# A change to a kernel

A Trainium2 kernel in raw Bass. Each change is traced through the code before it is run; then its result is given, and at the end why.

## The inputs

The reference program's inputs, by name, type and shape:

~~~text
L0_attn_x: float32 [1, 2048, 512]
L0_attn_w_qkv: float32 [512, 1536]
L0_attn_w_out: float32 [512, 512]
L0_attn_q_gain: float32 [16]
L0_ffn_gate_w: float32 [512, 8]
L0_ffn_w_gate: float32 [8, 512, 352]
L0_ffn_w_up: float32 [8, 512, 352]
L0_ffn_w_down: float32 [8, 352, 512]
L0_ffn_sw_gate: float32 [512, 704]
L0_ffn_sw_up: float32 [512, 704]
L0_ffn_sw_down: float32 [704, 512]
~~~

## The kernel

This version passes the check below. Parts that the changes do not touch are left out, as marked.

~~~python
from contextlib import ExitStack
import numpy as np
import concourse.bass as bass
import concourse.mybir as mybir
F32 = mybir.dt.float32
F32R = mybir.dt.float32r
BF16 = mybir.dt.bfloat16
I32 = mybir.dt.int32
U32 = mybir.dt.uint32
ALU = mybir.AluOpType
ACT = mybir.ActivationFunctionType
AX = mybir.AxisListType.X
P = 128
T, D = 2048, 512
NT, KC = T // P, D // P
HEADS, HD = 16, 32
HG = 4
NG = HEADS // HG
CH = 512
NC, TPC = T // CH, CH // P
E, TOPK, FH, FS = 8, 2, 352, 704
MAX_TILES = TOPK * T // P + E - 1
# ... lines 23 to 26 left out
STEP_AT = [0, 4, 12, 24, 40]
# ... lines 28 to 46 left out
         [0, 1, 2, 3, 5, 6, 4, 7, 11, 13, 12, 8, 10, 9, 14, 15]]
DIRECT = {0, 1, 2, 3, 4, 12, 16, 23, 24, 33, 37, 38, 39}
DIRECT_LAST = {0, 1, 2, 3, 5, 12, 13, 22, 24, 31, 32, 33, 38}
ADDING = [i for i in range(NC) if any(n not in DIRECT for n in range(STEP_AT[i], STEP_AT[i + 1]))]
# ... lines 51 to 62 stand in the diff
def first_added(g, i):
    return min(n for n in range(STEP_AT[i], STEP_AT[i + 1]) if n not in direct_of(g))
def work_at(table, slot, g):
    at, at_first = table
    if g == 0:
        for (c, part), n in at_first.items():
            if n == slot:
                yield 0, c, part
    else:
        for (c, part), n in at.items():
            if n == slot:
                yield g, c, part
    if g + 1 < NG:
        for (c, part), n in at.items():
            if n == slot - SLOTS:
                yield g + 1, c, part
PROJECT, NORMALISE, ROTATE = (PROJECT_AT, PROJECT_FIRST), (NORMALISE_AT, NORMALISE_FIRST), (ROTATE_AT, ROTATE_FIRST)
TURN, STACK = (TURN_AT, TURN_FIRST), (STACK_AT, STACK_FIRST)
def step_of(slot):
    i = max(n for n in range(NC) if STEP_AT[n] <= slot)
    return i, ORDER[i][slot - STEP_AT[i]]
def slot_of_key(i, j):
# ... lines 85 to 91 stand in the diff
            return ctx.enter_context(nc.semaphore(name))
        BASE = -(-nc.sbuf_base // 32) * 32
        TOP = 229344
        def at(name, offset, shape, dt):
            size = int(np.prod(shape[1:])) * (2 if dt == BF16 else 4)
            assert BASE + offset + size <= TOP, (name, offset, size)
# ... lines 98 to 111 stand in the diff
        qk = [qk_even, qk_odd]
        squares = at("squares", 180224, [P, 2, TPC, HG, HD], F32)
        squares_third = at("squares_third", 69632, [P, 2, TPC, HG, HD], F32)
        squares_second = at("squares_second", 196608, [P, 2, TPC, HG, HD], F32)
        rope_prod = at("rope_prod", 207360, [P, 2, 2, TPC, HG // 2, HD // 2], F32)
        wqkv_raw = at("wqkv_raw", 129024, [P, KC, 3 * P], F32)
# ... lines 118 to 121 left out
        cos = at("cos", 202752, [P, NC, TPC, HD // 2], F32)
        sin = at("sin", 204800, [P, NC, TPC, HD // 2], F32)
        ident = at("ident", 209408, [P, P], F32)
# ... lines 125 to 129 left out
        shift = at("shift", 210176, [P, HEADS // 2], F32)
        sq_sum = at("sq_sum", 210208, [P, 2, TPC, HG], F32)
        inv_norm = at("inv_norm", 210464, [P, 2, TPC, HG], F32)
        newton = at("newton", 210592, [P, 2, TPC, HG], F32)
        shift_now = at("shift_now", 212128, [P, 2], F32)
        inv_col = at("inv_col", 210720, [P, CH // 32], F32)
        scores = ctx.enter_context(nc.psum_tensor("scores", [P, 2, 2, CH], F32))
        bank = [ctx.enter_context(nc.psum_tensor(f"bank{n}", [P, CH], F32)) for n in range(4)]
        y_ps, sums_ps, qkv_ps, turn_ps = bank
        y_dram = nc.dram_tensor("y_scratch", [NG, P, T], F32, kind="Internal").ap()
        turn_dram = nc.dram_tensor("turn_scratch", [NC, 2, 2, P, CH], F32, kind="Internal").ap()
# ... lines 141 to 148 stand in the diff
        normed = sem("normed")
        q_products, k_products, q_roped, k_roped = sem("q_products"), sem("k_products"), sem("q_roped"), sem("k_roped")
        turned, turn_high, turn_low = sem("turned"), sem("turn_high"), sem("turn_low")
        turn_stored = [sem(f"turn_stored{n}") for n in range(2)]
# ... lines 153 to 159 left out
        x1T_h = at("x1T_h", 0, [P, KC, T], F32R)
        x1T_l = at("x1T_l", 32768, [P, KC, T], F32R)
        x1 = at("x1", 65536, [P, NT, D], F32)
        x_res = at("x_res", 193536, [P, 4, D], F32)
        rows = at("rows", 106496, [P, 4, D], F32)
        y_raw = at("y_raw", 114688, [P, 4, NG, P], F32)
        wo_l = at("wo_l", 122880, [P, NG, D], F32R)
        gw_raw = at("gw_raw", 131072, [P, KC, E], F32)
        gw_split = at("gw_split", 131200, [P, KC, 2 * E], F32R)
        part = at("part", 201728, [2 * E, 2, CH], F32)
        wo_raw = at("wo_raw", 176128, [P, NG, D], F32)
        wo_h = at("wo_h", 185344, [P, NG, D], F32R)
        y_h = at("y_h", 98304, [P, 2, NG, P], F32R)
        y_l = at("y_l", 102400, [P, 2, NG, P], F32R)
        y_first = [at(f"y_first{n}", 8192 * (n // 2) + 4096 + 2048 * (n % 2), [P, NG, P], F32) for n in range(TPC)]
        x_first = [at(f"x_first{n}", 16384 + 8192 * (n // 2) + 4096 + 2048 * (n % 2), [P, D], F32) for n in range(TPC)]
        GATE, UP, DOWN = 0, 2 * KC * FH, 4 * KC * FH
# ... lines 177 to 346 left out
        def load_x_row(sp, t):
            sp.dma_start(x_of(t), x_rows[t * P:(t + 1) * P, :]).then_inc(x_row_loaded[t % 8], 16)
        def load_piece(sp, lot, piece):
# ... lines 350 to 356 left out
            to, n = raw[:, start:], src.shape[1]
            if piece < 2:
                sp.dma_start(to[:, 0:KC * n].rearrange("p (k n) -> p k n", k=KC), src.rearrange("(k p) n -> p k n", p=P)).then_inc(ffn_loaded[piece], 16)
            else:
                sp.dma_start(to[:, 0:2 * D].rearrange("p (k n) -> p k n", k=2), src[0:2 * P].rearrange("(k p) n -> p k n", p=P)).then_inc(ffn_loaded[piece], 16)
                p0 = MIXED if lot == 0 else 0
                sp.dma_start(to[p0:p0 + src.shape[0] - 2 * P, 2 * D:3 * D], src[2 * P:]).then_inc(ffn_loaded[piece], 16)
        def tail_sync(sp):
            for n in range(2):
                sp.wait_ge(y_stored[n], 16 * NC * NG // 2)
            sp.wait_ge(y_ready, NC * NG)
            for t in range(TPC, 2 * TPC):
                load_x_row(sp, t)
            for t in range(2 * TPC, NT):
# ... lines 371 to 373 left out
                if t == 2 * TPC:
                    sp.wait_ge(sums_done, len(ADDING) * NG)
                    sp.wait_ge(wo_low, NG + 1)
# ... lines 377 to 412 left out
        def tail_tensor(pe):
            pe.wait_ge(wo_high, NG + 1)
            pe.wait_ge(wo_low, NG + 1)
            for t in range(NT):
# ... lines 417 to 420 left out
                for m, (ys, ws) in enumerate(((y_h, wo_h), (y_l, wo_h), (y_h, wo_l))):
                    for g in range(NG):
                        mm = nc.tensor.matmul(z_ps[t % 4], ys[:, t % 2, g, :], ws[:, g, :],
                                              start=(m == 0 and g == 0), stop=(m == 2 and g == NG - 1))
                mm.then_inc(projected, 1)
# ... lines 426 to 453 left out
        def pe_tile(pe, j, half, odd):
# ... lines 455 to 473 left out
            if has_last(j):
# ... lines 475 to 477 left out
                for k, (k0, kn) in enumerate(HC):
                    mm = nc.tensor.transpose(ht_ps[0:kn, k * P:(k + 1) * P], hidden[:, k0:k0 + kn], ident[:])
                mm.then_inc(hid_turned, 1)
# ... lines 481 to 487 left out
        def pe_tile_down(pe, j):
# ... lines 489 to 497 left out
            for m, (hs, low) in enumerate(((ht_h, 0), (ht_l, 0), (ht_h, 1))):
                for k, (k0, kn) in enumerate(HC):
                    mm = nc.tensor.matmul(out_tile[:], hs[0:kn, k, :], moving(slot_before, DOWN + (low * 3 + k) * D, D, kn),
                                          start=(m == 0 and k == 0), stop=(m == 2 and k == 2))
            mm.then_inc(tile_done, 1)
        def xt_of(i):
            return (xt_second_h, xt_second_l) if isinstance(i, int) and i == 1 else (xt_h, xt_l)
        def tile_product(to, slot, first, j):
            high, low_part = xt_of(j)
            for m, (xs, low) in enumerate(((high, 0), (low_part, 0), (high, 1))):
                for k in range(KC):
                    mm = nc.tensor.matmul(to[:, 0:FH], xs[:, k, :], moving(slot, first + (low * KC + k) * FH, FH),
                                          start=(m == 0 and k == 0), stop=(m == 2 and k == KC - 1))
            return mm
        def turn_x_tile(pe, i, half, odd):
# ... lines 513 to 521 left out
            for k in range(KC):
                mm = nc.tensor.transpose(xt_ps[:, k * P:(k + 1) * P], (x_second if second else x_tile[odd])[:, k * P:(k + 1) * P], ident[:])
            mm.then_inc(xs_turned, 1)
        def pe_turn_x1(pe, s):
# ... lines 526 to 528 left out
            for k in range(KC):
                mm = nc.tensor.transpose(x1T_ps[s % 2][:, k * P:(k + 1) * P], x1[:, s, k * P:(k + 1) * P], ident[:])
            mm.then_inc(x1_turned, 1)
        def pe_parts(pe, c):
# ... lines 533 to 536 left out
            for m, xs in enumerate((x1T_h, x1T_l)):
                for k in range(KC):
                    mm = nc.tensor.matmul(part_ps[0:2 * E, :], gw_split[:, k, :], xs[:, k, c * CH:(c + 1) * CH],
                                          start=(m == 0 and k == 0), stop=(m == 1 and k == KC - 1))
            mm.then_inc(part_done, 1)
        def pe_logits(pe, c):
            pe.wait_ge(part_copied, c + 1)
            for tt in range(TPC):
                t = TPC * c + tt
                mm = nc.tensor.transpose(logits_ps[:, 2 * E * t:2 * E * (t + 1)], part[:, c % 2, tt * P:(tt + 1) * P], ident[0:2 * E, 0:2 * E])
            mm.then_inc(logits_done, 1)
        def act_copy_parts(act, c):
# ... lines 549 to 551 left out
            nc.scalar.copy(part[:, c % 2], part_ps[0:2 * E, :]).then_inc(part_copied, 1)
        def moving(slot, first, n, rows_=P):
            return ffn_w[0:rows_, bass.ds(slot, 1), first:first + n].rearrange("p a n -> p (a n)")
        def pe_shared(pe, half):
# ... lines 556 to 559 left out
            for c in range(NC + 1):
                for hc, (p0, p1) in enumerate(shared_chunks(half)):
                    b = half * NC + c
                    if c < NC:
# ... lines 564 to 566 left out
                        for which in range(1 if p0 else 2):
                            if half == 1 and c == 0 and hc == 0:
                                pe.wait_ge(ffn_low, PIECES * (lot - 1) + which + 1)
                            for m, (xs, low) in enumerate(((x1T_h, 0), (x1T_l, 0), (x1T_h, 1))):
                                for k in range(KC):
                                    mm = nc.tensor.matmul(scores[:, which, n % 2, :], stationary(half, slot, which, low, k, hc),
                                                          xs[:, k, c * CH:(c + 1) * CH],
                                                          start=(m == 0 and k == 0), stop=(m == 2 and k == KC - 1))
                            mm.then_inc(gated, 2 if p0 else 1)
# ... lines 576 to 586 left out
                    if half == 1 and hc == 0 and c == 1:
                        pe.wait_ge(tile_copied, MAX_TILES)
# ... lines 589 to 605 left out
        def pe_shared_down(pe, half, slot, c, tt, parts):
# ... lines 607 to 612 left out
            for k in parts:
                k0, k1 = shared_chunks(half)[k]
                for m, (hs, low) in enumerate(((hid_h, 0), (hid_l, 0), (hid_h, 1))):
                    mm = nc.tensor.matmul(bank[n % 2][:], hs[k0:k1, k, tt * P:(tt + 1) * P], shared_down(half, slot, low, k),
                                          start=(m == 0 and k == 0), stop=(m == 2 and k == 2))
            if parts[-1] == 2:
                mm.then_inc(down_done, 1)
# ... lines 620 to 629 left out
        def act_split_y(act, t):
            act.wait_ge(y_loaded[t % 4], 16 * (t // 4 + 1))
            if t == 0:
                act.wait_ge(scores_ready, 2 * SLOTS * NG)
            if t >= 2:
                act.wait_ge(projected, t - 1)
            nc.scalar.copy(y_h[:, t % 2], y_of(t)).then_inc(y_high, 1)
        def tail_scalar(act):
            for t in range(NT + 2):
# ... lines 639 to 643 left out
                if t in LOT0_HIGH_AT:
                    piece = LOT0_HIGH_AT.index(t)
                    act.wait_ge(ffn_loaded[piece], 16 if piece < 2 else 32)
                    if piece == 0:
                        act.wait_ge(pv_done, SLOTS * NG)
# ... lines 649 to 665 left out
        def act_split_x(act, i, odd):
# ... lines 667 to 673 left out
            nc.scalar.copy(xt_of(i)[0][:], xt_ps.rearrange("p (k n) -> p k n", k=KC)).then_inc(xt_high, 1)
            if not isinstance(i, int) or i + 2 < MAX_TILES:
                act.dma_start(x_tile[odd][:], xs_dram[bass.ds((i + 2) * P, P), :]).then_inc(xs_loaded[odd], 16)
        def act_tile(act, j, half, odd):
# ... lines 678 to 682 left out
            if has_last(j):
# ... lines 684 to 687 left out
                nc.scalar.copy(ht_h[0:FH - 2 * P, 2], ht_ps[0:FH - 2 * P, 2 * P:3 * P]).then_inc(ht_high, 1)
            if has_next(j):
                act_split_x(act, j + 1, 1 - odd)
            if has_last(j):
# ... lines 692 to 694 left out
                nc.scalar.copy(y_tile[:, 1 - odd], out_tile[:]).then_inc(tile_copied, 1)
# ... lines 696 to 705 left out
        def act_shared(act, half):
            for c in range(NC):
                b = half * NC + c
                for hc, (p0, p1) in enumerate(shared_chunks(half)):
# ... lines 710 to 713 left out
                    if half == 1 and n == 3 * NC:
                        act.wait_ge(ht_low, MAX_TILES)
                        for i in range(2):
                            act.wait_ge(ys_stored[i], 16 * ((MAX_TILES + 1 - i) // 2))
                    nc.scalar.activation(silu[p0:p1, n % 2], scores[0:p1 - p0, 0, n % 2, :], ACT.Silu).then_inc(silu_done, 1)
# ... lines 719 to 723 left out
                    nc.scalar.copy(hid_h[p0:p1, hc], silu[p0:p1, n % 2]).then_inc(hid_high, 1)
# ... lines 725 to 771 left out
        def tail_vector(dve):
# ... lines 773 to 799 left out
            for i in range(TPC // 2, TPC):
                t = NT - TPC + i
                dve.wait_ge(last_powered, 1 if i < TPC - 1 else 2)
                nc.vector.tensor_scalar(x1[:, t], x1[:, t], moments[:, i, 0:1], last_rstd[:, i:i + 1],
                                        ALU.subtract, ALU.mult).then_inc(last_ready, 1)
# ... lines 805 to 815 left out
        def last_deviations(dve, tt):
# ... lines 817 to 823 left out
            part = slice(tiles[0], tiles[-1] + 1)
            nc.vector.tensor_scalar(last_var[:, part], moments[:, part, 1], LN_EPS, None, ALU.add).then_inc(last_steps, 1)
        def pool_last(pool, n):
            part = slice(0, TPC - 1) if n == 0 else slice(TPC - 1, TPC)
# ... lines 828 to 831 left out
        def dve_split_x(dve, i):
            dve.wait_ge(xt_high, i + 1)
            high, low = xt_of(i)
            nc.vector.tensor_tensor(low[:], xt_ps.rearrange("p (k n) -> p k n", k=KC), high[:].bitcast(F32),
                                    ALU.subtract).then_inc(xt_low, 1)
        def dve_tile(dve, j, half, odd):
            if has_last(j):
# ... lines 839 to 841 left out
                nc.vector.tensor_tensor(ht_l[0:FH - 2 * P, 2], ht_ps[0:FH - 2 * P, 2 * P:3 * P],
                                        ht_h[0:FH - 2 * P, 2].bitcast(F32), ALU.subtract).then_inc(ht_low, 1)
# ... lines 844 to 858 left out
        def dve_x1T(dve, s):
            dve.wait_ge(x1T_high, s + 1)
            nc.vector.tensor_tensor(x1T_l[:, :, s * P:(s + 1) * P],
                                    x1T_ps[s % 2].rearrange("p (k n) -> p k n", k=KC),
                                    x1T_h[:, :, s * P:(s + 1) * P].bitcast(F32), ALU.subtract).then_inc(x1T_low, 1)
        def dve_shared(dve, half):
            for c in range(NC):
                b = half * NC + c
                for hc, (p0, p1) in enumerate(shared_chunks(half)):
# ... lines 868 to 870 left out
                    nc.vector.tensor_tensor(silu[p0:p1, n % 2], silu[p0:p1, n % 2], scores[p0:p1, 0 if p0 else 1, n % 2, :], ALU.mult).then_inc(product_done, 1)
# ... lines 872 to 875 left out
                    nc.vector.tensor_tensor(hid_l[p0:p1, hc], silu[p0:p1, n % 2], hid_h[p0:p1, hc].bitcast(F32), ALU.subtract).then_inc(hid_low, 1)
# ... lines 877 to 1033 left out
        def pool_split_wo(pool, piece):
            if piece == 0:
                pool.wait_ge(wo_loaded, 32)
                for which in range(2):
                    pool.wait_ge(turn_stored[which], 32 * NC * NG)
# ... lines 1039 to 1046 left out
            nc.gpsimd.tensor_tensor(low, raw_part, high.bitcast(F32), ALU.subtract).then_inc(wo_low, 1)
        def tail_gpsimd(pool):
            for t in range(NT):
# ... lines 1050 to 1052 left out
                nc.gpsimd.tensor_tensor(y_l[:, t % 2], y_of(t), y_h[:, t % 2].bitcast(F32), ALU.subtract).then_inc(y_low, 1)
# ... lines 1054 to 1062 left out
            pool.wait_ge(zero_filled, 16 * MAX_TILES)
# ... lines 1064 to 1081 left out
            for lot in range(2, LOTS):
                if lot >= 3:
                    pool.wait_ge(tile_done, pool.value_load(start_int[0:1, lot - 2:lot - 1], min_val=1, max_val=MAX_TILES + 1))
                for piece in range(PIECES):
                    split_piece(pool, lot, piece)
            pool.wait_ge(tile_done, MAX_TILES + 1)
            for i in range(2):
                pool.wait_ge(ys_stored[i], 16 * ((MAX_TILES + 1 - i) // 2))
# ... lines 1090 to 1101 left out
        x_rows = x.rearrange("b s d -> (b s) d")
        block = ctx.enter_context(nc.Block())
        def later(g):
            return not isinstance(g, int) or g > 0
        def sums_before(g, i):
            return len(ADDING) * g + ADDING.index(i)
        def has_following(g):
            return not isinstance(g, int) or g + 1 < NG
        def each_group(engine, group):
            for g in range(NG):
                group(g)
        def added(g, slot):
            return (SLOTS - len(DIRECT) - len(ADDING)) * g + sum(n not in direct_of(g) and not is_first(g, n) for n in range(slot + 1))
        def is_first(g, slot):
# ... lines 1116 to 1139 stand in the diff
                if part == 0:
                    sp.wait_ge(zero_made, 1)
                sp.dma_start(rows.rearrange("r d -> (r d)").rearrange("(p m n) -> p m n", p=P, n=P),
                             zeros[:].unsqueeze(1).broadcast_to([P, D // P, P])).then_inc(zero_filled, 16)
            def store_turned(g, c, which):
# ... lines 1145 to 1147 left out
                sp.wait_ge(turn_low, n + 1)
                sp.dma_start(turn_dram[c, which, 1], turned_l[:, which].bitcast(F32)).then_inc(turn_stored[which], 16)
            def stack(g, c, which):
                C = NC * g + c
                stacked, to = ((q_stacked, q_stack[:, c % 2]), (k_stacked, k_stack[:, :, c * CH:(c + 1) * CH]))[which]
# ... lines 1153 to 1161 left out
                for s, part in enumerate(parts):
                    sp.dma_start(to[s * HD:(s + 1) * HD].bitcast(F32),
                                 turn_dram[c, which, part].rearrange("(h d) n -> d h n", d=HD)).then_inc(stacked, 16)
# ... lines 1165 to 1168 left out
            def group(g):
                for slot in range(SLOTS):
# ... lines 1171 to 1179 left out
                    if slot == LOAD_W_AT:
# ... lines 1181 to 1183 left out
                        else:
# ... lines 1185 to 1187 left out
                            sp.dma_start(wo_raw[:], w_out.rearrange("(g p) n -> p g n", p=P)).then_inc(wo_loaded, 16)
                            sp.dma_start(gw_raw[:], gate_w.rearrange("(k p) n -> p k n", p=P)).then_inc(wo_loaded, 16)
# ... lines 1190 to 1193 left out
                if not has_following(g):
                    sp.wait_ge(pv_done, SLOTS * NG)
# ... lines 1196 to 1200 left out
            for kind, n in OPENING:
                if kind == "t":
# ... lines 1203 to 1205 left out
            for g in range(NG):
                group(g)
            tail_sync(sp)
        def pe_project(g, c, tt):
# ... lines 1210 to 1217 stand in the diff
            tok = slice((TPC * c + tt) * P, (TPC * c + tt + 1) * P)
            for m, (xs, ws) in enumerate(((xT_h, wqkv_h), (xT_l, wqkv_h), (xT_h, wqkv_l))):
# ... lines 1220 to 1243 stand in the diff
                nc.tensor.wait_ge(k_roped, 2 * (C + 1))
            if later(g) or c or which:
                nc.tensor.wait_ge(turn_low, 2 * C + which)
            for tt in range(TPC):
                mm = nc.tensor.transpose(turn_ps[:, tt * P:(tt + 1) * P],
                                         qk[c % 2][:, which, tt].rearrange("p h d -> p (h d)"), ident[:])
            mm.then_inc(turned, 1)
        def pe_scores(g, slot):
# ... lines 1252 to 1255 left out
            if slot == first_diagonal(i):
                nc.tensor.wait_ge(k_stacked, 48 * (NC * g + i + 1))
            lo = max(0, (j - TPC * i) * P)
            for p in range(2):
# ... lines 1260 to 1267 stand in the diff
                    mm = nc.tensor.matmul(scores[:, p, hh, lo:CH], k_stack[0:3 * HD, h, j * P:(j + 1) * P],
                                          q_stack[0:3 * HD, i % 2, h, lo:CH], start=True, stop=not by_product)
                    if by_product:
                        mm = nc.tensor.matmul(scores[:, p, hh, lo:lo + P], ident_b[:], mask_b[:],
                                              start=False, stop=True)
                mm.then_inc(scores_ready, 1)
# ... lines 1274 to 1283 left out
        def pool_mask(g, slot):
# ... lines 1285 to 1288 left out
            nc.gpsimd.affine_select(out=block, in_=block, compare_op=ALU.is_ge, fill=0.0, base=0,
                                    pattern=[[0, HG], [1, P]], channel_multiplier=-1).then_inc(masked, 1)
        def pe_values(g, slot):
            i, j = step_of(slot)
            n, step = SLOTS * g + slot, NC * g + i
            if i in ADDING and slot == STEP_AT[i + 1] - 1:
                pe_sums(g, i)
            wait_exponents(nc.tensor, g, slot)
            if slot == STEP_AT[i] and (later(g) or i):
# ... lines 1298 to 1300 left out
            if slot in direct_of(g):
                first = min(direct_of(g) & set(range(STEP_AT[i], STEP_AT[i + 1]))) == slot
                if first and (later(g) or i):
                    nc.tensor.wait_ge(sums_read, step)
                for h in range(HG):
                    nc.tensor.matmul(sums_ps[HD * h:HD * (h + 1), lo:CH], ones[:], exponents(g, slot)[:, h, lo:CH],
                                     start=first, stop=(slot == last))
            for h in range(HG):
                mm = nc.tensor.matmul(y_ps[HD * h:HD * (h + 1), lo:CH],
                                      v_sb[:, j, HD * h:HD * (h + 1)], exponents(g, slot)[:, h, lo:CH],
                                      start=(slot == STEP_AT[i]), stop=(slot == last))
            mm.then_inc(pv_done, 1)
        def pe_sums(g, i):
            nc.tensor.wait_ge(sum_dve, added(g, STEP_AT[i + 1] - 1))
            for h in range(HG):
                mm = nc.tensor.matmul(sums_ps[HD * h:HD * (h + 1), :], ones[:], key_sum[:, h, :],
                                      start=False, stop=(STEP_AT[i + 1] - 1 not in direct_of(g)))
            mm.then_inc(sums_done, 1)
        @block.tensor
# ... lines 1320 to 1328 stand in the diff
            def group(g):
                for slot in range(SLOTS):
                    pe_scores(g, slot)
                    for work in work_at(PROJECT, slot, g):
# ... lines 1333 to 1341 stand in the diff
            pe_values(NG - 1, SLOTS - 1)
            tail_tensor(pe)
# ... lines 1344 to 1351 stand in the diff
            nc.scalar.wait_ge(qkv_done, n + 1)
            if tt == 0 and (later(g) or c >= 2):
                nc.scalar.wait_ge(turned, 2 * (C - 1))
# ... lines 1355 to 1368 stand in the diff
            if later(g) or c:
                nc.scalar.wait_ge(turn_stored[which], 32 * C)
            nc.scalar.copy(turned_h[:, which], turn_ps[:]).then_inc(turn_high, 1)
        def act_copy_y(g, i):
            step = NC * g + i
            nc.scalar.wait_ge(pv_done, SLOTS * g + STEP_AT[i + 1])
            if later(g) or i >= 2:
                nc.scalar.wait_ge(y_stored[i % 2], 16 * (NC // 2 * g + i // 2))
            elif i == 0:
                nc.scalar.wait_ge(norm_steps, 13 + 1)
            nc.scalar.copy(y_norm[:, i % 2, :], y_ps[:]).then_inc(y_copied, 1)
        def act_exp(g, slot):
# ... lines 1381 to 1397 stand in the diff
                nc.scalar.activation(exponents(g, slot)[:, 2 * p:2 * p + 2, lo:CH], scores[:, p, :, lo:CH], ACT.Exp,
# ... lines 1399 to 1405 stand in the diff
                    act_copy_qkv(0, n // TPC, n % TPC)
                else:
                    act_turn_high(0, n // 2, n % 2)
            def group(g):
                if not later(g):
# ... lines 1411 to 1413 left out
                nc.scalar.copy(shift_now[:], shift[:, bass.ds(2 * g, 2)]).then_inc(shift_copied, 1)
                act.wait_ge(shift_copied, g + 1)
                for slot in range(SLOTS):
                    act_exp(g, slot)
                    if slot in STEP_AT and (slot or later(g)):
# ... lines 1419 to 1424 left out
                    if not later(g):
                        for t in LATE_X_AT.get(slot, []):
                            act_x_high(t)
            each_group(act, group)
            act_split_y(act, 0)
            act_copy_y(NG - 1, NC - 1)
# ... lines 1431 to 1441 stand in the diff
                if do == 0:
                    nc.vector.tensor_scalar(out.bitcast(I32), arg.bitcast(I32), 1, None, ALU.arith_shift_right).then_inc(ready, 1)
                else:
# ... lines 1445 to 1457 left out
        def dve_norms(g, c, inside=None):
            C = NC * g + c
            nc.vector.wait_ge(qkv_copied, 4 * (C + 1))
# ... lines 1461 to 1464 left out
            if later(g) or c:
# ... lines 1466 to 1470 left out
        def dve_rotate(g, c):
            C = NC * g + c
            nc.vector.wait_ge(inv_normed, C + 1)
            rows = qk[c % 2][:].rearrange("p w t h d -> p (w t h) d")
            nc.vector.tensor_tensor(rows, rows, inv_norm[:].rearrange("p w t h -> p (w t h)").unsqueeze(2)
                                    .broadcast_to([P, 2 * TPC * HG, HD]), ALU.mult).then_inc(normed, 1)
            rotate(nc.vector, 0, C, c, q_products, q_roped)
        def rotate(engine, which, C, c, products, done):
# ... lines 1479 to 1488 left out
            engine.tensor_tensor(first, first, prod[:, 0], ALU.subtract).then_inc(done, 1)
            engine.tensor_tensor(second, second, prod[:, 1], ALU.add).then_inc(done, 1)
        def dve_turn_low(g, c, which):
            n = 2 * (NC * g + c) + which
            nc.vector.wait_ge(turn_high, n + 1)
            nc.vector.tensor_tensor(turned_l[:, which], turn_ps[:], turned_h[:, which].bitcast(F32),
                                    ALU.subtract).then_inc(turn_low, 1)
# ... lines 1496 to 1522 left out
        def dve_shift(dve):
            dve.wait_ge(tables_loaded, 16 * (3))
# ... lines 1525 to 1529 left out
            nc.vector.tensor_tensor(shift[:], pairs[:, :, 0], pairs[:, :, 1], ALU.max).then_inc(shift_steps, 1)
            dve.wait_ge(shift_steps, 3)
            nc.vector.tensor_scalar(shift[:], shift[:], EXP_SAFE, 0.0, ALU.subtract, ALU.max).then_inc(shift_steps, 1)
            dve.wait_ge(shift_steps, 4)
            nc.vector.tensor_scalar(shift[:], shift[:], -1.0, None, ALU.mult).then_inc(shift_steps, 1)
        @block.vector
        def _(dve):
            for kind, n in OPENING_LOW:
                if kind == "x":
# ... lines 1539 to 1544 stand in the diff
                    dve_norms(0, n)
                elif kind == "rotate":
                    dve_rotate(0, n)
                else:
                    dve_turn_low(0, n // 2, n % 2)
            def group(g):
                for slot in range(SLOTS):
                    for work in work_at(TURN, slot, g):
                        dve_turn_low(*work)
                    if not later(g):
                        for t in LATE_X_AT.get(slot, []):
                            dve_x_low(t)
                    if slot in STEP_AT and (slot or later(g)):
# ... lines 1558 to 1568 left out
            dve_outputs(NG - 1, NC - 1)
            tail_vector(dve)
        def pool_split_w(g):
            nc.gpsimd.wait_ge(w_high, g + 1)
            nc.gpsimd.tensor_tensor(wqkv_l[:], wqkv_raw[:], wqkv_h[:].bitcast(F32), ALU.subtract).then_inc(w_low, 1)
        def pool_rotate(g, c):
            rotate(nc.gpsimd, 1, NC * g + c, c, k_products, k_roped)
        @block.gpsimd
        def _(pool):
            nc.gpsimd.memset(zeros[:], 0.0).then_inc(zero_made, 1)
            nc.gpsimd.memset(ones_b[:], 1.0)
            nc.gpsimd.memset(ident[:], 0.0)
# ... lines 1581 to 1584 left out
            nc.gpsimd.affine_select(out=ident[:], in_=ident[:], compare_op=ALU.not_equal, fill=1.0, base=0,
                                    pattern=[[-1, P]], channel_multiplier=1).then_inc(consts_ready, 1)
            nc.gpsimd.affine_select(out=ident_b[:], in_=ident_b[:], compare_op=ALU.not_equal, fill=1.0, base=0,
                                    pattern=[[-1, P]], channel_multiplier=1)
            nc.gpsimd.affine_select(out=mask_b[:], in_=mask_b[:], compare_op=ALU.is_ge, fill=MASKED, base=0,
# ... lines 1590 to 1596 stand in the diff
            def group(g):
                for slot in range(SLOTS):
                    if is_selected(slot):
                        pool_mask(g, slot)
                    for gg, c, _ in work_at(ROTATE, slot, g):
                        pool_rotate(gg, c)
                    if slot == SPLIT_W_AT and has_following(g):
                        pool_split_w(g + 1)
# ... lines 1605 to 1608 left out
def kernel(L0_attn_x, L0_attn_w_qkv, L0_attn_w_out, L0_attn_q_gain, L0_ffn_gate_w, L0_ffn_w_gate, L0_ffn_w_up,
           L0_ffn_w_down, L0_ffn_sw_gate, L0_ffn_sw_up, L0_ffn_sw_down):
    import concourse.bacc as bacc
    from concourse.bass_utils import run_bass_kernel_spmd
# ... lines 1613 to 1622 stand in the diff
            for name, a in arrays.items()]
    out = nc.dram_tensor("out", L0_attn_x.shape, F32, kind="ExternalOutput").ap()
    build(nc, *args, out)
    result = run_bass_kernel_spmd(nc, [arrays], core_ids=[0])
    return result.results[0]["out"]
~~~

## The check

Each version is built for the chip and then run in the instruction-level simulator with its race detector on. The run must end, and the outputs must be finite and agree with the reference within bounds. A version can fail by a data race, a semaphore race, a deadlock, NaN or inf, wrong values, a read of memory that it has not written, or a refusal by the build. The simulator fills memory that was never written with NaN and refuses most reads of bytes that still belong to an earlier tile. The race detector takes semaphore waits and drains, with what follows from them, as order. Queue order serves between TensorE's matmuls and transposes, except in the row-tile case below; on another engine it does not order a compute instruction's write after an earlier compute instruction's read, whatever the distance. It also counts as data races, when nothing orders them, two engines on one PSUM bank and 32-partition quadrant, reads included; two matmuls from different row tiles of one tiling mode into one bank and quadrant; and two Pool instructions in which different Q7 cores both read or both write the same 16 partitions, the cores being counted from each operand's start partition. A wait on an engine's compute instruction covers its earlier compute instructions. Most reads of SBUF or PSUM bytes last written under another tensor's name are refused, padding included.

## Change 1, to the kernel above

~~~diff
--- before.py
+++ after.py
@@ -51,12 +51,13 @@
 MASK_BY_PRODUCT = {7, 20, 21, 22, 38, 39}
 EARLY = 3 * TPC
 LATE_X_AT = {1: [12], 2: [13], 3: [14], 5: [15]}
-OPENING = [("x", 0), ("x", 1), ("p", 0), ("x", 2), ("p", 1), ("x", 3), ("x", 4), ("p", 2), ("x", 5), ("x", 6),
-           ("p", 3), ("x", 7), ("x", 8), ("p", 4), ("x", 9), ("x", 10), ("p", 5), ("p", 6), ("t", 0), ("p", 7),
-           ("x", 11), ("t", 1), ("p", 8), ("p", 9), ("p", 10), ("p", 11), ("t", 2)]
-OPENING_LOW = [("x", 0), ("w", 0), ("x", 1), ("x", 2), ("x", 3), ("x", 4), ("x", 5), ("x", 6), ("shift", 0), ("norm", 0),
-               ("x", 7), ("rotate", 0), ("t", 0), ("x", 8), ("x", 9), ("norm", 1), ("t", 1), ("x", 10), ("x", 11), ("rotate", 1),
-               ("t", 2)]
+X_UNITS = [[0], [1], [2], [3]] + [[t, t + 1] for t in range(TPC, NT, 2)]
+OPENING = [("p", n) for n in range(9)] + [("t", 0), ("p", 9), ("t", 1), ("p", 10), ("p", 11), ("t", 2)]
+OPENING_HIGH = [("x", 0), ("x", 1), ("x", 2), ("p", 0), ("x", 3), ("p", 1), ("x", 4), ("x", 5), ("p", 2), ("x", 6), ("x", 7),
+                ("p", 3), ("p", 4), ("x", 8), ("p", 5), ("x", 9), ("p", 6), ("x", 10), ("p", 7), ("x", 11), ("p", 8),
+                ("t", 0), ("p", 9), ("t", 1), ("p", 10), ("p", 11), ("t", 2)]
+OPENING_LOW = [("x", 0), ("w", 0), ("x", 1), ("x", 2), ("x", 3), ("x", 4), ("x", 5), ("x", 6), ("x", 7), ("shift", 0), ("norm", 0),
+               ("x", 8), ("rotate", 0), ("x", 9), ("x", 10), ("t", 0), ("x", 11), ("t", 1), ("norm", 1), ("rotate", 1), ("t", 2)]
 FILL_AT = [3, 5, 6, 9, 10, 14, 20, 21, 22, 23, 25, 28, 30]
 def direct_of(g):
     return DIRECT_LAST if isinstance(g, int) and g == NG - 1 else DIRECT
@@ -85,7 +86,7 @@
     return STEP_AT[i] + ORDER[i].index(j)
 def first_diagonal(i):
     return min(slot_of_key(i, j) for j in range(TPC * i, TPC * (i + 1)))
-def build(nc, x, w_qkv, w_out, q_gain, gate_w, w_gate, w_up, w_down, sw_gate, sw_up, sw_down,
+def build(nc, x, x_across, w_qkv, w_out, q_gain, gate_w, w_gate, w_up, w_down, sw_gate, sw_up, sw_down,
           rope_cos, rope_sin, numbers, out):
     with ExitStack() as ctx:
         def sem(name):
@@ -98,14 +99,13 @@
             return nc.alloc_sbuf_tensor_at(name, shape, dt, offset=BASE + offset)
         xT_h = at("xT_h", 0, [P, KC, T], F32R)
         xT_l = at("xT_l", 32768, [P, KC, T], F32R)
+        xT_raw = at("xT_raw", 32768, [P, KC, T], F32)
         k_stack = at("k_stack", 65536, [P, HG, T], F32R)
         q_stack = at("q_stack", 98304, [P, 2, HG, CH], F32R)
         v_sb = at("v_sb", 114688, [P, NT, P], F32)
         wqkv_h = at("wqkv_h", 122880, [P, KC, 3 * P], F32R)
         wqkv_l = at("wqkv_l", 129024, [P, KC, 3 * P], F32R)
         probs = at("probs", 135168, [P, 4, HG, CH], F32)
-        x_early = at("x_early", 135168, [P, EARLY, D], F32)
-        x_late = at("x_late", 167936, [P, NT - EARLY, D], F32)
         key_sum = at("key_sum", 167936, [P, HG, CH], F32)
         qk_even = at("qk_even", 176128, [P, 2, TPC, HG, HD], F32)
         qk_odd = at("qk_odd", 192512, [P, 2, TPC, HG, HD], F32)
@@ -141,8 +141,8 @@
         consts_ready, mask_filled = sem("consts_ready"), sem("mask_filled")
         tables_loaded = sem("tables_loaded")
         shift_steps, shift_copied = sem("shift_steps"), sem("shift_copied")
-        x_loaded = [sem(f"x_loaded{n}") for n in range(NT)]
-        x_turned, xT_high, xT_low = sem("x_turned"), sem("xT_high"), sem("xT_low")
+        x_loaded = [sem(f"x_loaded{n}") for n in range(len(X_UNITS))]
+        xT_high, xT_low = sem("xT_high"), sem("xT_low")
         w_loaded, w_high, w_low = sem("w_loaded"), sem("w_high"), sem("w_low")
         qkv_done, qkv_copied = sem("qkv_done"), sem("qkv_copied")
         norm_steps, inv_normed, sums_inverted = sem("norm_steps"), sem("inv_normed"), sem("sums_inverted")
@@ -1116,24 +1116,24 @@
             return slot not in direct_of(g) and slot == first_added(g, step_of(slot)[0])
         def exponents(g, slot):
             return key_sum[:] if is_first(g, slot) else probs[:, slot % 4]
-        def x_tile_in(t):
-            return x_early[:, t] if t < EARLY else x_late[:, t - EARLY]
-        def xT_bank(t):
-            return scores[:, (t % 4) // 2, t % 2, :] if t < EARLY else turn_ps[:]
+        def qkv_bank(n):
+            return scores[:, 1, 1, :] if n < EARLY and n % 2 == 0 else qkv_ps
         def load_w(sp, g):
-            for part in range(3):
-                col = part * D + g * P
-                sp.dma_start(wqkv_raw[:, :, part * P:(part + 1) * P],
-                             w_qkv.rearrange("(k p) n -> p k n", p=P)[:, :, col:col + P]).then_inc(w_loaded, 16)
+            sp.dma_start(wqkv_raw[:], w_qkv[g]).then_inc(w_loaded, 16)
+        def load_x(sp, n):
+            tok = slice(X_UNITS[n][0] * P, (X_UNITS[n][-1] + 1) * P)
+            sp.dma_start(xT_raw[:, :, tok], x_across[:, :, tok]).then_inc(x_loaded[n], 16)
         @block.sync
         def _(sp):
-            sp.dma_start(x_early[:, 0], x_rows[0:P, :]).then_inc(x_loaded[0], 16)
+            load_x(sp, 0)
             load_w(sp, 0)
-            for t in range(1, NT):
-                sp.dma_start(x_tile_in(t), x_rows[t * P:(t + 1) * P, :]).then_inc(x_loaded[t], 16)
+            for n in range(1, 6):
+                load_x(sp, n)
             for to, of in ((cos, rope_cos), (sin, rope_sin)):
-                sp.dma_start(to[:].rearrange("p c t f -> p (c t) f"), of.rearrange("(t p) f -> p t f", p=P)).then_inc(tables_loaded, 16)
+                sp.dma_start(to[:].rearrange("p c t f -> p (c t f)"), of).then_inc(tables_loaded, 16)
             sp.dma_start(gain[:], q_gain.rearrange("(a h) -> a h", a=1).broadcast_to([P, HEADS])).then_inc(tables_loaded, 16)
+            for n in range(6, len(X_UNITS)):
+                load_x(sp, n)
             sp.dma_start(tile_numbers[:], numbers.rearrange("(a h) -> a h", a=1).broadcast_to([P, MAX_TILES])).then_inc(numbers_loaded, 16)
             def fill_zeros(part):
                 rows = xs_dram[part * P:(part + 1) * P, :]
@@ -1210,8 +1210,10 @@
             n = 4 * (NC * g + c) + tt
             if tt == 0 and c == 0:
                 nc.tensor.wait_ge(w_high, g + 1)
-            if later(g) or c or tt:
+            if n >= EARLY:
                 nc.tensor.wait_ge(qkv_copied, n)
+            elif n >= 2:
+                nc.tensor.wait_ge(qkv_copied, n - 1)
             if not later(g):
                 nc.tensor.wait_ge(xT_high, TPC * c + tt + 1)
                 nc.tensor.wait_ge(xT_low, TPC * c + tt + 1)
@@ -1220,24 +1222,11 @@
                 if tt == 0 and c == 0 and m == 2:
                     nc.tensor.wait_ge(w_low, g + 1)
                 for k in range(KC):
-                    mm = nc.tensor.matmul(qkv_ps[:, 0:3 * P], xs[:, k, tok], ws[:, k, :],
+                    mm = nc.tensor.matmul(qkv_bank(n)[:, 0:3 * P], xs[:, k, tok], ws[:, k, :],
                                           start=(m == 0 and k == 0), stop=(m == 2 and k == KC - 1))
             mm.then_inc(qkv_done, 1)
-        def pe_turn_x(t):
-            nc.tensor.wait_ge(x_loaded[t], 16)
-            if t == EARLY:
-                nc.tensor.wait_ge(turn_low, 4)
-            elif t > EARLY:
-                nc.tensor.wait_ge(xT_low, t)
-            elif t >= 4:
-                nc.tensor.wait_ge(xT_low, t - 3)
-            for k in range(KC):
-                mm = nc.tensor.transpose(xT_bank(t)[:, k * P:(k + 1) * P], x_tile_in(t)[:, k * P:(k + 1) * P], ident[:])
-            mm.then_inc(x_turned, 1)
         def pe_turn(g, c, which):
             C = NC * g + c
-            if not later(g) and c == 2:
-                nc.tensor.wait_ge(xT_low, NT)
             if which == 0:
                 nc.tensor.wait_ge(q_roped, 2 * (C + 1))
             else:
@@ -1260,8 +1249,9 @@
                 if later(g) or slot:
                     nc.tensor.wait_ge(exp_done, 2 * n + p - 1)
                 elif p == 0:
-                    nc.tensor.wait_ge(xT_low, EARLY)
                     nc.tensor.wait_ge(triangle_made, 1)
+                else:
+                    nc.tensor.wait_ge(qkv_copied, EARLY - 1)
                 for hh in range(2):
                     h = 2 * p + hh
                     by_product = slot in MASK_BY_PRODUCT
@@ -1320,9 +1310,7 @@
         def _(pe):
             pe.wait_ge(consts_ready, 1)
             for kind, n in OPENING:
-                if kind == "x":
-                    pe_turn_x(n)
-                elif kind == "p":
+                if kind == "p":
                     pe_project(0, n // TPC, n % TPC)
                 else:
                     pe_turn(0, n // 2, n % 2)
@@ -1333,9 +1321,6 @@
                         pe_project(*work)
                     for work in work_at(TURN, slot, g):
                         pe_turn(*work)
-                    if not later(g):
-                        for t in LATE_X_AT.get(slot, []):
-                            pe_turn_x(t)
                     if slot or later(g):
                         pe_values(g if slot else g - 1, (slot - 1) % SLOTS)
             each_group(pe, group)
@@ -1344,8 +1329,8 @@
         def squares_of(g, c):
             return (squares, squares_second, squares_third, squares)[c] if not later(g) else squares
         def act_x_high(t):
-            nc.scalar.wait_ge(x_turned, t + 1)
-            nc.scalar.copy(xT_h[:, :, t * P:(t + 1) * P], xT_bank(t).rearrange("p (k n) -> p k n", k=KC)).then_inc(xT_high, 1)
+            nc.scalar.wait_ge(x_loaded[next(n for n, unit in enumerate(X_UNITS) if t in unit)], 16)
+            nc.scalar.copy(xT_h[:, :, t * P:(t + 1) * P], xT_raw[:, :, t * P:(t + 1) * P]).then_inc(xT_high, 1)
         def act_copy_qkv(g, c, tt):
             C = NC * g + c
             n = 4 * C + tt
@@ -1355,14 +1340,14 @@
             if tt == 0 and c == 0:
                 nc.scalar.wait_ge(w_high, g + 1)
                 nc.scalar.wait_ge(w_low, g + 1)
-            rows = qkv_ps[:, 0:2 * P].rearrange("p (w h d) -> p w h d", w=2, h=HG)
+            rows = qkv_bank(n)[:, 0:2 * P].rearrange("p (w h d) -> p w h d", w=2, h=HG)
             nc.scalar.copy(qk[c % 2][:, :, tt], rows)
             if tt == 0 and (later(g) or c == 3):
                 nc.scalar.wait_ge(norm_steps, 13 * (C - 1) + 1)
             nc.scalar.activation(squares_of(g, c)[:, :, tt], rows, ACT.Square)
             if later(g):
                 nc.scalar.wait_ge(pv_done, SLOTS * (g - 1) + slot_of_key(3, TPC * c + tt) + 1)
-            nc.scalar.copy(v_sb[:, TPC * c + tt, :], qkv_ps[:, 2 * P:3 * P]).then_inc(qkv_copied, 1)
+            nc.scalar.copy(v_sb[:, TPC * c + tt, :], qkv_bank(n)[:, 2 * P:3 * P]).then_inc(qkv_copied, 1)
         def act_turn_high(g, c, which):
             C = NC * g + c
             nc.scalar.wait_ge(turned, 2 * C + which + 1)
@@ -1381,17 +1366,13 @@
             i, j = step_of(slot)
             n = SLOTS * g + slot
             lo = max(0, (j - TPC * i) * P)
-            if not later(g) and slot == 0:
-                nc.scalar.wait_ge(x_turned, EARLY)
             if later(g) or slot >= 4:
                 nc.scalar.wait_ge(pv_done, n - 3)
                 before = added(g if slot >= 4 else g - 1, (slot - 4) % SLOTS)
                 if later(g) or before:
                     nc.scalar.wait_ge(sum_dve, before)
             if is_first(g, slot):
-                if not later(g) and i == ADDING[0]:
-                    nc.scalar.wait_ge(x_turned, NT)
-                else:
+                if later(g) or i != ADDING[0]:
                     nc.scalar.wait_ge(sums_done, sums_before(g, i))
             for p in range(2):
                 nc.scalar.wait_ge(scores_ready, 2 * n + p + 1)
@@ -1399,7 +1380,7 @@
                                      bias=shift_now[:, p:p + 1]).then_inc(exp_done, 1)
         @block.scalar
         def _(act):
-            for kind, n in OPENING:
+            for kind, n in OPENING_HIGH:
                 if kind == "x":
                     act_x_high(n)
                 elif kind == "p":
@@ -1431,11 +1412,14 @@
             tail_scalar(act)
         def dve_x_low(t):
             nc.vector.wait_ge(xT_high, t + 1)
-            nc.vector.tensor_tensor(xT_l[:, :, t * P:(t + 1) * P], xT_bank(t).rearrange("p (k n) -> p k n", k=KC),
+            nc.vector.tensor_tensor(xT_l[:, :, t * P:(t + 1) * P], xT_raw[:, :, t * P:(t + 1) * P],
                                     xT_h[:, :, t * P:(t + 1) * P].bitcast(F32), ALU.subtract).then_inc(xT_low, 1)
         def dve_split_w(g):
-            nc.vector.wait_ge(w_loaded, 48 * (g + 1))
+            nc.vector.wait_ge(w_loaded, 16 * (g + 1))
             nc.vector.tensor_copy(wqkv_h[:], wqkv_raw[:]).then_inc(w_high, 1)
+        def dve_first_w_low():
+            nc.vector.wait_ge(w_high, 1)
+            nc.vector.tensor_tensor(wqkv_l[:], wqkv_raw[:], wqkv_h[:].bitcast(F32), ALU.subtract).then_inc(w_low, 1)
         def dve_rsqrt(out, work, arg, ready, steps, inside=None):
             n = steps
             for do in range(2):
@@ -1539,6 +1523,7 @@
                     dve_x_low(n)
                 elif kind == "w":
                     dve_split_w(0)
+                    dve_first_w_low()
                 elif kind == "shift":
                     dve_shift(dve)
                 elif kind == "norm":
@@ -1590,7 +1575,6 @@
                                     pattern=[[1, P]], channel_multiplier=-1).then_inc(triangle_made, 1)
             nc.gpsimd.affine_select(out=tri_b[:], in_=ones_b[:], compare_op=ALU.is_gt, fill=0.0, base=0,
                                     pattern=[[1, P]], channel_multiplier=-1).then_inc(tables_made, 1)
-            pool_split_w(0)
             pool.wait_ge(tables_loaded, 48)
             for c in range(2):
                 pool_rotate(0, c)
@@ -1613,10 +1597,14 @@
     half = HD // 2
     inv_freq = np.float32(10000.0) ** (-np.arange(half, dtype=np.float32) / np.float32(half))
     theta = np.arange(T, dtype=np.float32)[:, None] * inv_freq.astype(np.float32)[None, :]
-    arrays = dict(x=L0_attn_x, w_qkv=L0_attn_w_qkv, w_out=L0_attn_w_out, q_gain=L0_attn_q_gain,
+    x_across = L0_attn_x.reshape(T, KC, P).transpose(2, 1, 0)
+    w_grouped = L0_attn_w_qkv.reshape(KC, P, 3, NG, P).transpose(3, 1, 0, 2, 4).reshape(NG, P, KC, 3 * P)
+    def by_row(table):
+        return table.reshape(NT, P, half).transpose(1, 0, 2).reshape(P, NT * half)
+    arrays = dict(x=L0_attn_x, x_across=x_across, w_qkv=w_grouped, w_out=L0_attn_w_out, q_gain=L0_attn_q_gain,
                   gate_w=L0_ffn_gate_w, w_gate=L0_ffn_w_gate, w_up=L0_ffn_w_up, w_down=L0_ffn_w_down,
                   sw_gate=L0_ffn_sw_gate, sw_up=L0_ffn_sw_up, sw_down=L0_ffn_sw_down,
-                  rope_cos=np.cos(theta), rope_sin=np.sin(theta), numbers=np.arange(MAX_TILES, dtype=np.float32))
+                  rope_cos=by_row(np.cos(theta)), rope_sin=by_row(np.sin(theta)), numbers=np.arange(MAX_TILES, dtype=np.float32))
     arrays = {name: np.ascontiguousarray(a) for name, a in arrays.items()}
     nc = bacc.Bacc("TRN2", target_bir_lowering=False, num_devices=1)
     args = [nc.dram_tensor(name, a.shape, mybir.dt.from_np(a.dtype), kind="ExternalInput").ap()
~~~

### Trace

1. The diff, hunk by hunk.
 - `X_UNITS` (four single tiles, then six pairs, 10 units). `OPENING` loses its "x" entries; a separate `OPENING_HIGH` drives ScalarE; `OPENING_LOW` is reordered for VectorE.
 - `build` takes `x_across`.
 - `xT_raw` is placed at 32768, the bytes of `xT_l`; `x_early` and `x_late` go.
 - `x_loaded` has 10 semaphores; `x_turned` goes.
 - `x_tile_in` and `xT_bank` go; `qkv_bank(n)` alternates `scores[:, 1, 1, :]` with `qkv_ps`. `load_w` is one DMA, `load_x` is new, and the cos and sin loads are reshaped.
 - `pe_project` gets new `qkv_copied` waits; `pe_turn_x` is removed, along with the `xT_low` wait in `pe_turn`.
 - `pe_scores` drops `xT_low` and gains `qkv_copied >= EARLY - 1` for p = 1 at slot 0.
 - The ScalarE functions read `xT_raw` and `qkv_bank(n)`; `act_exp` loses its `x_turned` waits.
 - VectorE takes over the first `w_low`; Pool loses `pool_split_w(0)`.
 - The host prepares `x_across`, grouped weights and tables by row.

2. Input loads. `load_x(sp, n)` writes `xT_raw[:, :, tok]`. Unit 0 is tokens 0 to 127, unit 4 is 512 to 767, unit 9 is 1792 to 2047. `x_across` is `reshape(T, KC, P).transpose(2, 1, 0)`, shape [128, 4, 2048], which matches. Each semaphore receives one 16, and `act_x_high` waits 16 on the unit that holds t. Tile 5 finds unit 4, and tile 15 finds unit 9. Each unit has its own semaphore, so no `x_loaded` semaphore is shared by two DMAs in flight.

3. Is the alias of `xT_raw` and `xT_l` safe? ScalarE reads `xT_raw` for tile t and increments `xT_high`. VectorE waits `xT_high >= t + 1`, reads `xT_raw`, and writes the same elements as `xT_l`. Input and output match element for element, and no later reader uses `xT_raw` for that tile. The wait on `xT_high` closes it.

4. Weights. `load_w` gives one 16 per group, and `dve_split_w` now waits `16 * (g + 1)`. The host shape [NG, 128, 4, 384] matches `wqkv_raw`. `dve_first_w_low` waits `w_high >= 1`, which orders it after the copy on the same engine; the Trainium skill says that a same-engine read after write needs such a wait. `wqkv_l` and `wqkv_raw` both start at 129024, so the subtraction runs in place. `w_low` reaches 1 from VectorE in place of Pool, and `pool_split_w(1)` brings the next increment.

5. The two projection banks. Projection 0 goes to `scores[:, 1, 1, :]` and 1 to `qkv_ps`. Projection 2 waits `qkv_copied >= 1`, so the copy of 0 is finished. Projection 11 waits 10, so copy 9 is finished. Projection 12 goes to `qkv_ps` and waits 12, covering copy 11. The last increment in `act_copy_qkv` is on its third read, and it covers the two before. At slot 0, scores for p = 1 wait `qkv_copied >= 11`, which covers copy 10, the last even one. No bank conflict is found here.

6. The new ScalarE order is tested against its waits. `OPENING_HIGH` ends `("x", 11), ("p", 8), ("t", 0), ("p", 9), ("t", 1), ...`. Entry ("p", 8) calls `act_copy_qkv(0, 2, 0)`, with C = 2, n = 8 and tt = 0. Its opening waits are `nc.scalar.wait_ge(qkv_done, n + 1)`, that is 9, and, because tt is 0 and c is 2, `nc.scalar.wait_ge(turned, 2 * (C - 1))`, that is 2. The second wait protects `qk[0]`, which both transposes of chunk 0 read. Can `turned` reach 2 while ScalarE stands here?

7. `turned` in the opening. Each `pe_turn` ends with `mm.then_inc(turned, 1)`. TensorE's `OPENING` is p0 to p8, t0, p9, t1, p10, p11, t2. Projection 8 gives `qkv_done` 9. Projection 9 waits `qkv_copied >= 8`, which copies 0 to 7 supply, so it does not block. t0 is `pe_turn(0, 0, 0)`: `later(g)`, c and which are all false, so it has no `turn_low` wait, and once q is rotated it raises `turned` to 1.

8. t1 is `pe_turn(0, 0, 1)`. Its lines are `if later(g) or c or which:` and `nc.tensor.wait_ge(turn_low, 2 * C + which)`. With C = 0 and which = 1 this is `turn_low >= 1`. The increment comes from `dve_turn_low(0, 0, 0)`, which first waits `turn_high >= 1`. That comes from `act_turn_high(0, 0, 0)`, which is ("t", 0) on ScalarE, placed after ("p", 8).

9. The cycle therefore reads:
 - ScalarE at copy 8 waits for `turned` 2.
 - TensorE at t1 waits for `turn_low` 1.
 - VectorE at t0 waits for `turn_high` 1.
 - ScalarE would raise `turn_high` only after copy 8.

 Does another increment break it? In the printed lines `turned` is raised only in `pe_turn`, `turn_high` only in `act_turn_high`, and `turn_low` only in `dve_turn_low`. TensorE has no third transpose before t1. The Trainium skill states that ScalarE's queue is strict FIFO, so ("t", 0) cannot overtake ("p", 8).

10. Was the cycle in the kernel before? There the shared `OPENING` had `("t", 0), ("p", 7), ("x", 11), ("t", 1), ("p", 8)`. ScalarE did t0 and t1 before copy 8, and TensorE issued t1 before p8 as well, so `turned` was 2 in time. The new order of `OPENING_HIGH` moves copy 8 ahead of both, while the wait line is unchanged. The cycle is new.

11. Do the engines reach that point? ScalarE's earlier entries x0 to x11 need `x_loaded` for units 0 to 7. SyncE issues units 6 to 9 after the tables, with no wait among the printed opening loads. Copies 0 to 7 need `qkv_done` 1 to 8, and projections 0 to 7 need tiles 0 to 7, which VectorE splits before its shift and norm entries. Projection 8 needs `xT_low` 9, and VectorE's ("x", 8) follows ("norm", 0), which waits `qkv_copied >= 4` and is satisfied by then. Parts of the norm and rotate functions are left out, so their inner waits cannot be read. If one of them held, the run would still stop no later than this.

12. The remaining hunks, briefly. The cos view flattens to [128, 256], the shape of `by_row`. The score wait for p = 0 now has only `triangle_made` added, but its bank `scores[:, 0]` is no longer used by projections or transposes of x. The removed `x_turned` waits in `act_exp` protected `x_early` and `x_late`, which are gone. The `xT_low` wait removed from `pe_turn` protected `turn_ps`, no longer used for x. Each new compute operand is in SBUF or in PSUM read by ScalarE or written by TensorE, so no refusal is visible.

13. Weighing. The loads, aliases and banks before the stop are ordered by waits, and no race is found ahead of the cycle. The cycle of steps 6 to 9 does not depend on timing, because every link is a fixed count on an in-order queue. The forecast is a deadlock in the opening: ScalarE never leaves its wait for `turned` 2 at projection 8.

Verdict before the run: it deadlocks (chance of passing: 3 in 100).

### Result

The version deadlocked.

~~~text
DeadlockException: Deadlock detected!
simulate(): machine quiescent with 42 timeline(s) still parked — deadlock:
  core 0 I-11376: parked on SemWait { wait: SyncWait { sync_type: semaphore, id: 125, ant_name: Some("normed"), wait_mode: sem_ge_imm, wait_value: Some(2), wait_reg: None }, receive_overhead_ns: 35 }
  core 0 I-186: parked on SemWait { wait: SyncWait { sync_type: semaphore, id: 131, ant_name: Some("turn_high"), wait_mode: sem_ge_imm, wait_value: Some(1), wait_reg: None }, receive_overhead_ns: 0 }
  core 0 I-7267: parked on SemWait { wait: SyncWait { sync_type: semaphore, id: 130, ant_name: Some("turned"), wait_mode: sem_ge_imm, wait_value: Some(2), wait_reg: None }, receive_overhead_ns: 8 }
[cut]
~~~

## Trying a fix

Steps 6 to 9 found this fault. In the message, I-7267 waits for `turned` 2, the wait of copy 8, and I-186 for `turn_high` 1, VectorE's t0; the rest is cut. `OPENING_HIGH` must put both turns before copy 8, keeping its guard on `qk[0]`.

~~~diff
--- before.py
+++ after.py
@@ -55,6 +55,6 @@
 OPENING = [("p", n) for n in range(9)] + [("t", 0), ("p", 9), ("t", 1), ("p", 10), ("p", 11), ("t", 2)]
 OPENING_HIGH = [("x", 0), ("x", 1), ("x", 2), ("p", 0), ("x", 3), ("p", 1), ("x", 4), ("x", 5), ("p", 2), ("x", 6), ("x", 7),
-                ("p", 3), ("p", 4), ("x", 8), ("p", 5), ("x", 9), ("p", 6), ("x", 10), ("p", 7), ("x", 11), ("p", 8),
-                ("t", 0), ("p", 9), ("t", 1), ("p", 10), ("p", 11), ("t", 2)]
+                ("p", 3), ("p", 4), ("x", 8), ("p", 5), ("x", 9), ("p", 6), ("x", 10), ("p", 7), ("x", 11),
+                ("t", 0), ("t", 1), ("p", 8), ("p", 9), ("p", 10), ("p", 11), ("t", 2)]
 OPENING_LOW = [("x", 0), ("w", 0), ("x", 1), ("x", 2), ("x", 3), ("x", 4), ("x", 5), ("x", 6), ("x", 7), ("shift", 0), ("norm", 0),
                ("x", 8), ("rotate", 0), ("x", 9), ("x", 10), ("t", 0), ("x", 11), ("t", 1), ("norm", 1), ("rotate", 1), ("t", 2)]
~~~

ScalarE's t0 raises `turn_high` to 1, VectorE's t0 follows, and TensorE's t1 brings `turned` to 2. Projection 9 stands before t1 but waits only for `qkv_copied` 8, which copies 0 to 7 give; projection 10 needs copy 8, now free to run. Both engines still take projections in one order, so the banks keep their guards. A race after the old stop, or a wait on a left-out line, is the remaining risk. Chance of passing: 86 in 100.

The patched version passed the check.

The patched version passed, so the cycle is gone and nothing it hid fails the check; it was not run on a chip. The patch cures the fault. On ScalarE it gives up copy 8 ahead of both turns and copy 9 ahead of t1, and adds no wait. The try's "must put both turns before copy 8" is too strict: by the printed lines t0 alone ahead of copy 8 opens the cycle, since copy 8 waits for TensorE's t1 and not for ScalarE's; that order was not run. The try's "`turn_high` 1, VectorE's t0" misreads I-186: a number so far below ScalarE's I-7267 is likely SyncE's, before a store on left-out lines. The message also prints I-11376, a wait for `normed` 2, which VectorE's ("rotate", 1) would raise behind its t0. Nor does projection 9 wait "only" for `qkv_copied` 8: it also waits for `xT_high` 10 and `xT_low` 10, raised by ("x", 9), which stands ahead of ("t", 0) in both `OPENING_HIGH` and `OPENING_LOW`.

## Why change 1 failed

The rule is in the code: a fixed-count wait on an in-order queue is met only by increments that do not depend on entries behind it. The passing kernel's one shared `OPENING` had both transposes ahead of `("p", 8)`, on TensorE and ScalarE alike. A chip would hang too (not run): the Trainium skill gives ScalarE a strict FIFO queue.

The trace in hindsight. The forecast of a deadlock was right. Steps 6 to 9 decided it and hold. Step 11 left open whether hidden waits inside the norm and rotate functions hold, and step 7's condition that q be rotated rested on left-out lines of `rotate`. The patched version passed with those functions unchanged, so they were no second block. The patched run also bears out steps 3 to 5 and 12, which found the aliases, weights, banks and dropped waits sound.

To carry over. When one order list shared by several engines is split into a list per engine, walk each pair of entries that changed places and check every fixed-count wait in the earlier one against increments that now come from the later one, through the other engines.
